# A change to a kernel

A Trainium2 kernel in raw Bass. Each change is traced through the code before it is run; then its result is given, and at the end why.

## The inputs

From the reference program:

~~~python
kernel_name = 'mk_xattn_ffn_d1_seqx_r8_f7d8eb'
~~~

The reference program's inputs, by name, type and shape:

~~~text
x: float32 [32, 56, 128]
ctx_1024: float32 [32, 1500, 128]
mask_BxSxS2_bf1: bool [32, 56, 1500]
L0_xattn_Wk: float32 [128, 128]
L0_xattn_bk: float32 [128]
L0_xattn_Wq: float32 [128, 128]
L0_xattn_bq: float32 [128]
L0_xattn_Wv: float32 [128, 128]
L0_xattn_bv: float32 [128]
L0_xattn_Wo: float32 [128, 128]
L0_xattn_bo: float32 [128]
L0_ffn_gate_w: float32 [128, 8]
L0_ffn_gate_b: float32 [8]
L0_ffn_w1: float32 [8, 128, 512]
L0_ffn_b1: float32 [8, 512]
L0_ffn_w2: float32 [8, 512, 128]
L0_ffn_b2: float32 [8, 128]
~~~

## The kernel

This version passes the check below. Parts that the changes do not touch are left out, as marked.

~~~python
from contextlib import ExitStack
import numpy as np
import concourse.bass as bass
from concourse import mybir
B, S, S2, D = 32, 56, 1500, 128
H, HD = 16, 8
E, FF, TOP_K = 8, 512, 2
CAP = int(1.25 * B * S / E)
SLOT_TILES, SLOT_TILE = 3, 96
SLOTS = SLOT_TILE * SLOT_TILES
PAD = 64
PAIRS = B // 2
GP = 2
GROUPS = PAIRS // GP
GT = GP * 2 * PAD
UNITS = 2 * PAIRS
KEYS = S + 1
HP = H // 2
SLAB, SLABS = 32, 4
SH = SLAB // HD
VW = 2 * (HD + 1)
FC = FF // 128
WEIGHT, TOKEN, LOWER = D, D + E, D + E + 1
REC = D + E + 2
RECS = 3
N_DST = TOP_K * PAIRS * 128
FAR = 8192.0
GONE = -1.0e30
CHUNKS = [(n, 4) for n in range(0, PAIRS, 4)]
KQ = 4
KCH = 25
N_KCH = S2 // KQ // KCH
WARM_START, WARM_SLOTS = 11, 20
CB_BEFORE, CB_VALID, CB_CAUSAL, CB_BASE, CB_ONE = 128, 256, 384, 384 + S, 384 + S + GP * E
CB = CB_ONE + 128
WQK_LAST, WQK_HEAD, WQK_EXPERT, WQK_TOKEN = 2 * D + 3, 2 * D + 3 + E, 2 * D + 3 + E + SH, 2 * D + 3 + 2 * E + SH
WQK = WQK_TOKEN + PAIRS
WVO_GATE, WVO_GB, WVO_BO = 2 * D, 2 * D + E, 2 * D + E + GP * E
WVO = WVO_BO + D
SCALE = float(1.0 / np.sqrt(np.float32(HD)))
def act_order():
    uses = [("k", 0), ("norm", 0), ("q", 0), ("norm", 1), ("qk", 1), ("v", 0), ("norm", 2), ("qk", 2)]
    for g in range(1, GROUPS + 3):
        for kind, t in (("norm", g + 2), ("moe", g - 3), ("v", g), ("y", g - 2), ("qk", g + 2)):
            if 0 <= t < GROUPS:
                uses.append((kind, t))
    return {use: i for i, use in enumerate(uses)}
def post_order():
    uses = [("kept", 0), ("mean", 0)]
    for g in range(1, GROUPS + 3):
        for kind, t in (("mix", 2 * (g - 2) + 1), ("gate", g - 3), ("wo", g - 2), ("rank", g - 3), ("mix", 2 * (g - 1))):
            if 0 <= t < (PAIRS if kind == "mix" else GROUPS):
                uses.append((kind, t))
    return {use: i for i, use in enumerate(uses)}
RING, POST = act_order(), post_order()
def wait(eng, sem, value):
    if value <= 0:
        return
    eng.wait_ge(sem, value)
def hold(eng, passed):
    eng.sem_inc(passed, 1)
def build(nc, x, ctx_t, ctx, mask, wqk, wvo, consts_b, w1, b1, w2, b2, out):
    f32, bf16, i32, u8 = mybir.dt.float32, mybir.dt.bfloat16, mybir.dt.int32, mybir.dt.uint8
    ALU, ACT, X = mybir.AluOpType, mybir.ActivationFunctionType, mybir.AxisListType.X
    add, sub, mult = ALU.add, ALU.subtract, ALU.mult
    with ExitStack() as stack:
        def sb(name, shape, dt=f32):
            return stack.enter_context(nc.sbuf_tensor(name, shape, dt))
        def sem(name):
            return stack.enter_context(nc.semaphore(name))
        def dram(name, shape, dt=f32):
            return nc.dram_tensor(name, shape, dt, kind="Internal").ap()
        slots_d = dram("slots_d", (E * SLOTS, REC))
        choice_d = dram("choice_d", (N_DST, D))
        sums_d = dram("sums_d", (KQ * B, D))
        ident = sb("ident", [128, 128])
        warm = sb("warm", [128, 512], bf16)
        cb = sb("cb", [128, CB], bf16)
        ident_b, before, valid = cb[:, 0:128], cb[:, CB_BEFORE:CB_BEFORE + 128], cb[:, CB_VALID:CB_VALID + 128]
        causal, base_row, one_row_b = cb[:, CB_CAUSAL:CB_CAUSAL + S], cb[0:1, CB_BASE:CB_BASE + GP * E], cb[0:1, CB_ONE:CB]
        wqk_s = sb("wqk_s", [128, WQK])
        bk_s, bv_s = wqk_s[:, 2 * D + 1:2 * D + 2], wqk_s[:, 2 * D + 2:2 * D + 3]
        last_slot, head_of = wqk_s[:, WQK_LAST:WQK_LAST + E], wqk_s[:, WQK_HEAD:WQK_HEAD + SH]
        expert_no, token = wqk_s[:, WQK_EXPERT:WQK_EXPERT + E], wqk_s[:, WQK_TOKEN:WQK]
        bqs = sb("bqs", [128, 1])
        bk_head = sb("bk_head", [128, SH])
        minus_half, minus_one = sb("minus_half", [128, GP]), sb("minus_one", [128, GP])
# ... lines 88 to 90 left out
        b1_s = sb("b1_s", [128, E, FC])
        b2_s = sb("b2_s", [128, E, D])
# ... lines 93 to 98 left out
        bias = sb("bias", [128, PAIRS, PAD], bf16)
# ... lines 100 to 128 left out
        earlier = sb("earlier", [128, E], bf16)
# ... lines 130 to 132 left out
        slot_i = [sb(f"slot_i{i}", [128, TOP_K, GP], i32) for i in range(2)]
        w1_s = sb("w1_s", [128, E, FF])
        w2_s = sb("w2_s", [128, E, FC, D])
        xg = sb("xg", [SLOT_TILE, E, SLOT_TILES, REC])
        xgT = [sb(f"xgT{i}", [128, SLOTS]) for i in range(2)]
        hid = [sb(f"hid{i}", [128, FC, SLOTS]) for i in range(2)]
        b2w = sb("b2w", [SLOT_TILE, SLOT_TILES, D])
        ow = [sb(f"ow{i}", [SLOT_TILE, SLOT_TILES, D]) for i in range(2)]
        dst_i = [sb(f"dst_i{i}", [SLOT_TILE, SLOT_TILES], i32) for i in range(2)]
        upper = sb("upper", [SLOT_TILE, SLOT_TILES])
        zeros = sb("zeros", [128, E * SLOTS // 128, REC])
        chosen = sb("chosen", [128, TOP_K, PAIRS, D])
        score_p = stack.enter_context(nc.psum_tensor("score_p", [128, 2, 512], f32))
        bank = [score_p[:, i, :] for i in range(2)]
        bank += [stack.enter_context(nc.psum_tensor(f"bank{i}", [128, 512], f32)) for i in range(2, 8)]
# ... lines 148 to 154 left out
        passed = {n: sem(f"passed_{n}") for n in ("dve", "pool", "act")}
# ... lines 156 to 170 left out
        disp_out = [sem(f"disp_out{i}") for i in range(RECS)]
        w1_in, w2_in = sem("w1_in"), sem("w2_in")
        xg_in = [sem(f"xg_in{e}") for e in range(E)]
        xgT_d, xgT_ev, up_d, hid_a, hid_v = (sem(n) for n in ("xgT_d", "xgT_ev", "up_d", "hid_a", "hid_v"))
        down_d, b2w_d, upper_d, dst_d, ow_d = (sem(n) for n in ("down_d", "b2w_d", "upper_d", "dst_d", "ow_d"))
        comb_out = [sem(f"comb_out{i}") for i in range(2)]
        lower_in = sem("lower_in")
        upper_in = [sem(f"upper_in{c}") for c in range(len(CHUNKS))]
        lower_add, out_d, out_out = (sem(n) for n in ("lower_add", "out_d", "out_out"))
        block = stack.enter_context(nc.Block())
        slots_v = slots_d.rearrange("(e t p) r -> e p t r", t=SLOT_TILES, p=SLOT_TILE)
        choice_v = choice_d.rearrange("(k p n) d -> p k n d", k=TOP_K, p=128)
        w1v = w1.rearrange("e d f -> d e f")
        w2v = w2.rearrange("e (f p) d -> p e f d", p=128)
        def ring(kind, t):
            return ring_b[RING[kind, t] % 2]
        def filled(kind, t):
            return RING[kind, t] + 1
        def post(kind, t):
            return post_b[POST[kind, t] % 2]
        def posted(kind, t):
            return POST[kind, t] + 1
        def tile_in(sems, t):
            return sems[min(t, 2)]
        def down(e, t):
            if e == E - 1:
                return bank[(4, 5, 7)[t]][0:SLOT_TILE, 0:D]
            return bank[6 + e % 2][0:SLOT_TILE, D * t:D * (t + 1)]
        def load_upper(eng, c):
            n, size = CHUNKS[c]
            eng.dma_start(chosen[:, 1, n:n + size], choice_v[:, 1, n:n + size]).then_inc(upper_in[c], 16)
        def store(eng, c):
            n, size = CHUNKS[c]
            eng.wait_ge(out_d, c + 1)
            eng.dma_start(out[:, n:n + size, :], x2[:, n:n + size, :]).then_inc(out_out, 16)
        @block.sync
        def _(sp):
            sp.dma_start(xs[:, 0:GP, :], x[:, 0:GP, :]).then_inc(x_in[0], 16)
            sp.dma_start(ctxT[:, 0:2 * GP], ctx_t[:, 0:2 * GP]).then_inc(ctx_in[0], 16)
            sp.dma_start(xs[:, GP:2 * GP, :], x[:, GP:2 * GP, :]).then_inc(x_in[1], 16)
            sp.dma_start(ctxT[:, 2 * GP:4 * GP], ctx_t[:, 2 * GP:4 * GP]).then_inc(ctx_in[1], 16)
            sp.dma_start(xs[:, 2 * GP:, :], x[:, 2 * GP:, :]).then_inc(x_in[2], 16)
            sp.dma_start(ctxT[:, 4 * GP:], ctx_t[:, 4 * GP:]).then_inc(ctx_in[2], 16)
            sp.wait_ge(empties_done, 2)
            sp.wait_ge(wvo_in, 16)
            sp.dma_start(slots_d.rearrange("(p a) r -> p a r", p=128), zeros[:]).then_inc(slots_cleared, 16)
            for k in range(TOP_K):
                sp.dma_start(choice_v[:, k], chosen[:, 0]).then_inc(choices_cleared, 16)
            sp.dma_start(b1_s[:], b1).then_inc(wb_in, 16)
            sp.dma_start(b2_s[:], b2.partition_broadcast(128).rearrange("p (e d) -> p e d", e=E)).then_inc(wb_in, 16)
            sp.dma_start(w1_s[:], w1v).then_inc(w1_in, 16)
            sp.dma_start(w2_s[:], w2v).then_inc(w2_in, 16)
            for i in range(RECS):
                uses = len(range(i, GROUPS, RECS))
                sp.wait_ge(disp_out[i], 16 * TOP_K * GP * uses)
            for e in range(E):
                sp.dma_start(xg[:, e], slots_v[e]).then_inc(xg_in[e], 16)
            sp.wait_ge(comb_out[0], 16 * SLOT_TILES * 4)
            sp.wait_ge(comb_out[1], 16 * SLOT_TILES * 3)
            sp.dma_start(chosen[:, 0], choice_v[:, 0]).then_inc(lower_in, 16)
            sp.wait_ge(comb_out[1], 16 * SLOT_TILES * 4)
            for c in (0, 2):
                load_upper(sp, c)
            for c in (0, 2):
                store(sp, c)
            sp.wait_ge(out_out, 16 * len(CHUNKS))
            sp.wait_ge(slots_cleared, 16)
            sp.wait_ge(choices_cleared, 16 * TOP_K)
        @block.gpsimd
        def _(pool):
            gp = nc.gpsimd
            gp.memset(ident[:], 0.0).then_inc(const_step, 1)
            gp.memset(minus_half[:], -0.5).then_inc(const_step, 1)
            pool.wait_ge(const_step, 2)
            gp.affine_select(out=ident[:], in_=ident[:], compare_op=ALU.not_equal, fill=1.0, base=0,
                             pattern=[[-1, 128]], channel_multiplier=1).then_inc(ident_done, 1)
            gp.memset(minus_one[:], -1.0).then_inc(const_step, 1)
            gp.memset(mean[:], 0.0).then_inc(const_step, 1)
            gp.memset(earlier[:], 0.0).then_inc(earlier_d, 1)
            for i in range(2):
                gp.memset(vals[i][:], 0.0).then_inc(vals_clear, 1)
            def power1(t):
                pool.wait_ge(ve1_d, t + 1)
                wait(pool, xn_d, GP * t)
                gp.tensor_tensor(rs1[:], ve1[:], minus_half[:], ALU.pow).then_inc(rs1_d, 1)
# ... lines 256 to 280 left out
            def add_tokens(t):
                wait(pool, disp_out[t % RECS], 16 * TOP_K * GP * (t // RECS))
                gp.tensor_copy(rec[t % RECS][:, :, TOKEN], token[:, GP * t:GP * (t + 1)]).then_inc(token_d, 1)
            def power2(t):
                pool.wait_ge(ve2_d, t + 1)
                wait(pool, xn2_d, GP * t)
                gp.tensor_tensor(rs2[:], ve2[:], minus_half[:], ALU.pow).then_inc(rs2_d, 1)
# ... lines 288 to 301 left out
            def count(t):
                pool.wait_ge(post_d, posted("rank", t))
                for p in range(GP):
                    pool.wait_ge(earlier_d, GP * t + p + 1)
                    gp.tensor_tensor(earlier[:], earlier[:], taken[:, p, :], add).then_inc(earlier_d, 1)
# ... lines 307 to 321 left out
            def add_bo(t):
                gp.tensor_tensor(x2[:, GP * t:GP * (t + 1), :], xs[:, GP * t:GP * (t + 1), :],
                                 bo_s.unsqueeze(1).broadcast_to([128, GP, D]), add).then_inc(xbo_d, 1)
# ... lines 325 to 347 left out
                if g < 3:
                    for t in range(3 * g, min(3 * g + 3, GROUPS)):
                        add_bo(t)
            def send(e, i):
                if e == 0:
                    pool.wait_ge(choices_cleared, 16 * TOP_K)
                pool.wait_ge(dst_d, e + 1)
                for t in range(SLOT_TILES):
                    pool.wait_ge(ow_d, SLOT_TILES * e + t + 1)
                    hold(pool, passed["pool"])
                    gp.indirect_dma_start(
                        out=choice_d, out_offset=bass.IndirectOffsetOnAxis(ap=dst_i[i][:, t:t + 1], axis=0),
                        in_=ow[i][:, t, :], in_offset=None, bounds_check=N_DST - 1,
                        oob_is_err=False).then_inc(comb_out[i], 16)
            for e in range(E):
                send(e, e % 2)
        @block.scalar
        def _(act):
            sc = nc.scalar
            act.dma_start(wqk_s[:], wqk).then_inc(wqk_in, 16)
            act.dma_start(m8[:], mask).then_inc(mask_in, 16)
            act.dma_start(cb[:], consts_b).then_inc(consts_in, 16)
            act.dma_start(wvo_s[:], wvo).then_inc(wvo_in, 16)
            act.wait_ge(one_done, 1)
            sc.activation(rows_kept[:], one_row[0:1, 0:1], ACT.Exp).then_inc(table_in, 1)
            def normalise(t):
                act.wait_ge(nb1_d, t + 1)
                if t:
                    act.wait_ge(ring_d, filled("norm", t - 1))
                for p in range(GP):
                    sc.activation(xn[:, p, :], xs[:, GP * t + p, :], ACT.Identity, bias=nb1[:, p:p + 1],
                                  scale=rs1[:, p:p + 1]).then_inc(xn_d, 1)
            def empty_queries(kind, t):
                act.wait_ge(ring_d, filled(kind, t))
                wait(act, score_d, GP * (t - 1))
                return sc.activation(queries[t % 2][:], ring(kind, t)[:, 0:GT], ACT.Identity, bias=bqs[:], scale=SCALE)
            def empty_keys(kind, t, first):
                act.wait_ge(ring_d, filled(kind, t))
                wait(act, score_d, GP * (t - 1))
                for h in range(SH):
                    last = sc.activation(head_keys[t % 2][:, h, :].rearrange("p (b k) -> p b k", k=PAD)[:, :, 0:S],
                                         ring(kind, t)[:, first:first + 2 * GP * S].rearrange("p (b k) -> p b k", k=S),
                                         ACT.Identity, bias=bk_head[:, h:h + 1], scale=head_of[:, h:h + 1])
                return last
            def empty_qk(t):
                empty_queries("qk", t)
                empty_keys("qk", t, GT).then_inc(ring_ev, 1)
            def empty_norm(t):
                act.wait_ge(ring_d, filled("norm", t))
                if t:
                    act.wait_ge(ring_d, filled("qk" if t > 1 else "q", t - 1))
                sc.activation(xnT[:], ring("norm", t)[:, 0:GT], ACT.Copy).then_inc(ring_ev, 1)
# ... lines 400 to 412 left out
            def empty_y(t):
                act.wait_ge(ring_d, filled("y", t))
                if t:
                    act.wait_ge(post_d, posted("wo", t - 1))
                sc.activation(yT[:], ring("y", t)[:, 0:GT], ACT.Identity, bias=bv_s).then_inc(ring_ev, 1)
            def empty_moe(t):
                act.wait_ge(ring_d, filled("moe", t))
                if t:
                    act.wait_ge(post_d, posted("gate", t - 1))
                sc.activation(xn2T[:], ring("moe", t)[:, 0:GT], ACT.Copy).then_inc(ring_ev, 1)
            def exponential(n):
                if not 0 <= n < PAIRS:
                    return
                act.wait_ge(sub_d, n + 1)
                heads = probs[n % GP][:, :, 0:KEYS]
                sc.activation(heads, heads, ACT.Exp).then_inc(exp_d, 1)
            def evacuate(u):
                if not 0 <= u < UNITS:
                    return
                n, i = u // 2, u % 2
                act.wait_ge(probT_d, u + 1)
                if n >= 2:
                    act.wait_ge(post_d, posted("mix", n - 2))
                sc.activation(probsT[n % GP][:, 4 * i:4 * i + 4, :].rearrange("a h q -> a (h q)"), probT_b[i][:],
                              ACT.Copy).then_inc(probT_ev, 1)
            def ratios(t):
                act.wait_ge(gap_d, t + 1)
                wait(act, weigh_d, t)
                sc.activation(ratio[:], gap[:], ACT.Exp).then_inc(ratio_d, 1)
# ... lines 442 to 482 left out
                if 0 <= g + 3 < GROUPS:
                    empty_norm(g + 3)
            act.wait_ge(wb_in, 32)
            def expert(e, i):
                act.wait_ge(xgT_d, e + 1)
                sc.activation(xgT[i][:], bank[4 + i][:, 0:SLOTS], ACT.Copy).then_inc(xgT_ev, 1)
                for f in (0, 2):
                    act.wait_ge(up_d, FC * e + f + 1)
                    sc.activation(hid[i][:, f, :], bank[f][:, 0:SLOTS], ACT.Relu, bias=b1_s[:, e, f:f + 1])\
                        .then_inc(hid_a, 1)
            for e in range(E):
                expert(e, e % 2)
            act.wait_ge(comb_out[1], 16 * SLOT_TILES * 4)
            for c in (1, 3):
                load_upper(act, c)
            for c in (1, 3):
                store(act, c)
        @block.vector
        def _(dve):
            ve = nc.vector
            def stats(first, tiles, stat, mv, stat_d, mv_d, done):
                for p in range(GP):
                    ve.bn_stats(stat[:, p, :], tiles[:, first + p, :]).then_inc(stat_d, 1)
                dve.wait_ge(stat_d, done + GP)
                hold(dve, passed["dve"])
                for p in range(GP):
                    ve.bn_aggr(mv[:, p, :], stat[:, p, :]).then_inc(mv_d, 1)
                dve.wait_ge(mv_d, done + GP)
            def statistics1(t):
                dve.wait_ge(tile_in(x_in, t), 16)
                hold(dve, passed["dve"])
                stats(GP * t, xs, stat1, mv1[t % 2], stat1_d, mv1_d, GP * t)
                wait(dve, rs1_d, t)
                ve.tensor_scalar(ve1[:], mv1[t % 2][:, :, 1], 1e-5, None, add).then_inc(ve1_d, 1)
            def shift1(t):
                dve.wait_ge(rs1_d, t + 1)
                wait(dve, xn_d, GP * t)
                ve.scalar_tensor_tensor(nb1[:], mv1[t % 2][:, :, 0], -1.0, rs1[:], mult, mult).then_inc(nb1_d, 1)
            def keep(tiles, step):
                n = tiles.stop - tiles.start
                ve.tensor_tensor(mc[:, tiles, :], m8[:, tiles, :], causal.unsqueeze(1).broadcast_to([128, n, S]), mult)\
                    .then_inc(bias_step, 1)
                dve.wait_ge(bias_step, step + 1)
                ve.reduce_max(some[:, tiles], mc[:, tiles, :], X).then_inc(bias_step, 1)
# ... lines 527 to 537 left out
            def divide(n):
                t, p = n // GP, n % GP
                dve.wait_ge(post_d, posted("mix", n))
                heads = post("mix", n)[:, 0:HP * VW].rearrange("q (h d) -> q h d", d=HD + 1)
                ve.reciprocal(rden[:, p, :], heads[:, :, HD]).then_inc(rden_d, 1)
                dve.wait_ge(rden_d, n + 1)
                if t:
                    dve.wait_ge(ring_d, filled("y", t - 1))
                ve.tensor_tensor(y[:, p, :].rearrange("q (h d) -> q h d", d=HD), heads[:, :, 0:HD],
                                 rden[:, p, :].unsqueeze(2).broadcast_to([128, H, HD]), mult).then_inc(post_read, 1)
            def residual(t):
                dve.wait_ge(xbo_d, t + 1)
                dve.wait_ge(post_d, posted("wo", t))
                tiles = x2[:, GP * t:GP * (t + 1), :].rearrange("q p d -> q (p d)")
                ve.tensor_tensor(tiles, tiles, post("wo", t)[:, 0:GT], add).then_inc(post_read, 1)
            def statistics2(t):
                dve.wait_ge(post_read, posted("wo", t))
                hold(dve, passed["dve"])
                stats(GP * t, x2, stat2, mv2[t % 2], stat2_d, mv2_d, GP * t)
                wait(dve, rs2_d, t)
                ve.tensor_scalar(ve2[:], mv2[t % 2][:, :, 1], 1e-5, None, add).then_inc(ve2_d, 1)
            def records(t):
                dve.wait_ge(rs2_d, t + 1)
                wait(dve, disp_out[t % RECS], 16 * TOP_K * GP * (t // RECS))
                hold(dve, passed["dve"])
                for p in range(GP):
                    ve.tensor_scalar(rec[t % RECS][:, p, 0:D], x2[:, GP * t + p, :], mv2[t % 2][:, p, 0:1], rs2[:, p:p + 1],
                                     sub, mult).then_inc(xn2_d, 1)
# ... lines 566 to 587 left out
            def slots(t):
# ... lines 589 to 600 left out
                with nc.allow_low_precision(reason="slots are whole numbers, summed in float32"):
                    ve.reduce_sum(slot_i[t % 2][:], slot_k[:], X).then_inc(slot_d, 1)
            def mean_column(batches, last):
                dve.wait_ge(post_d, posted("mean", 0))
                ve.tensor_copy(ctxT[:, batches, S], post("mean", 0)[:, batches]).then_inc(meanT_ev, 1)
                if last:
                    dve.wait_ge(meanT_ev, 2)
                    dve.sem_inc(post_read, 1)
# ... lines 609 to 615 left out
            for i in range(2):
                ve.memset(vals[i][0:PAD, :, :, HD], 1.0)
                last = ve.memset(vals[i][PAD:128, :, :, VW - 1], 1.0)
            last.then_inc(vals_clear, 1)
            statistics1(0)
            dve.wait_ge(wqk_in, 16)
            ve.tensor_scalar(bqs[:], wqk_s[:, 2 * D:2 * D + 1], SCALE, None, mult).then_inc(bqs_done, 1)
            ve.tensor_scalar(bk_head[:], head_of, bk_s, None, mult).then_inc(bk_head_done, 1)
            shift1(0)
            dve.wait_ge(mask_in, 16)
            dve.wait_ge(consts_in, 16)
            keep(slice(0, GP), 0)
            ve.tensor_scalar(bias[:, 0:GP, 0:S], mc[:, 0:GP, :], -1.0, -GONE, add, mult).then_inc(bias_done, 1)
            dve.wait_ge(bias_step, 2)
            ve.tensor_scalar(bias[:, 0:GP, S], some[:, 0:GP], GONE, None, mult).then_inc(bias_done, 1)
            statistics1(1)
            keep(slice(GP, PAIRS), 2)
            dve.wait_ge(bias_step, 4)
            ve.tensor_scalar(bias[:, GP:, S], some[:, GP:], GONE, None, mult).then_inc(bias_gone, 1)
            shift1(1)
            softmax(0)
# ... lines 637 to 669 left out
                    statistics1(g + 4)
                if 0 <= g - 1 < GROUPS:
                    divide(GP * (g - 1))
            def expert(e, i):
                for f in (1, 3):
                    dve.wait_ge(up_d, FC * e + f + 1)
                    ve.tensor_scalar(hid[i][:, f, :], bank[f][:, 0:SLOTS], b1_s[:, e, f:f + 1], 0.0, add, ALU.max)\
                        .then_inc(hid_v, 1)
                dve.wait_ge(xg_in[e], 16)
                wait(dve, comb_out[i], 16 * SLOT_TILES * (e // 2))
                ve.tensor_scalar(upper[:], xg[:, e, :, LOWER], e - 0.5, float(PAIRS * 128), ALU.is_lt, mult)\
                    .then_inc(upper_d, 1)
                dve.wait_ge(upper_d, e + 1)
                ve.tensor_tensor(dst_i[i][:], upper[:], xg[:, e, :, TOKEN], add).then_inc(dst_d, 1)
                wait(dve, ow_d, SLOT_TILES * e)
                ve.tensor_tensor(b2w[:], b2_s[0:SLOT_TILE, e, :].unsqueeze(1).broadcast_to([SLOT_TILE, SLOT_TILES, D]),
                                 xg[:, e, :, WEIGHT + e].unsqueeze(2).broadcast_to([SLOT_TILE, SLOT_TILES, D]), mult)\
                    .then_inc(b2w_d, 1)
                dve.wait_ge(b2w_d, e + 1)
                for t in range(SLOT_TILES):
                    dve.wait_ge(down_d, SLOT_TILES * e + (t + 1 if e == E - 1 else SLOT_TILES))
                    ve.scalar_tensor_tensor(ow[i][:, t, :], down(e, t), xg[:, e, t, WEIGHT + e:WEIGHT + e + 1], b2w[:, t, :],
                                            mult, add).then_inc(ow_d, 1)
            dve.wait_ge(wb_in, 32)
            for e in range(E):
                expert(e, e % 2)
            dve.wait_ge(lower_in, 16)
            for c, (n, size) in enumerate(CHUNKS):
                tiles = x2[:, n:n + size, :]
                ve.tensor_tensor(tiles, tiles, chosen[:, 0, n:n + size, :], add).then_inc(lower_add, 1)
            for c, (n, size) in enumerate(CHUNKS):
                dve.wait_ge(upper_in[c], 16)
                dve.wait_ge(lower_add, c + 1)
                tiles = x2[:, n:n + size, :]
                ve.tensor_tensor(tiles, tiles, chosen[:, 1, n:n + size, :], add).then_inc(out_d, 1)
        @block.tensor
        def _(pe):
            mm, tr = nc.tensor.matmul, nc.tensor.transpose
            def take_ring(kind, t):
                wait(pe, ring_ev, RING[kind, t] - 1)
                return ring(kind, t)
            def take_post(kind, t):
                wait(pe, post_read, POST[kind, t] - 1)
                return post(kind, t)
            def transposes(to, tiles):
                for p in range(GP):
                    last = tr(to[:, 128 * p:128 * (p + 1)], tiles[:, p, 0:D], ident[:])
                return last
            def keep_warm(n):
                for _ in range(n):
                    mm(bank[0], warm[:, 0:128], warm[:], start=True, stop=True)
            def norm(t):
                pe.wait_ge(xn_d, GP * (t + 1))
                transposes(take_ring("norm", t), xn).then_inc(ring_d, 1)
            def project_queries(to):
                return mm(to[:, 0:GT], wqk_s[:, 0:D], xnT[:], start=True, stop=True)
            def project_keys(to, t, first):
                pe.wait_ge(tile_in(ctx_in, t), 16)
                return mm(to[:, first:first + 2 * GP * S], wqk_s[:, D:2 * D], ctxT[:, 2 * GP * t:2 * GP * (t + 1), 0:S],
                          start=True, stop=True)
            def project(t):
                pe.wait_ge(ring_ev, filled("norm", t))
                to = take_ring("qk", t)
                project_queries(to)
                project_keys(to, t, GT).then_inc(ring_d, 1)
# ... lines 735 to 744 left out
            def score_heads(i):
                return score_b[i].rearrange("q (h k) -> q h k", k=PAD)[:, :, 0:KEYS]
            def lay_bias(n, i, heads):
                mm(score_heads(i)[:, heads, :], ident_b,
                   bias[:, n, 0:KEYS].unsqueeze(1).broadcast_to([128, heads.stop - heads.start, KEYS]),
                   start=True, stop=False, skip_group_check=True)
# ... lines 751 to 805 left out
            def turn_y(t):
                pe.wait_ge(post_read, posted("mix", GP * t + 1))
                transposes(take_ring("y", t), y).then_inc(ring_d, 1)
            def turn_moe(t):
                pe.wait_ge(xn2_d, GP * (t + 1))
                transposes(take_ring("moe", t), rec[t % RECS]).then_inc(ring_d, 1)
            def output(t):
                pe.wait_ge(ring_ev, filled("y", t))
                to = take_post("wo", t)
                for p in range(GP):
                    last = mm(to[:, 128 * p:128 * (p + 1)], yT[:, 128 * p:128 * (p + 1)], wvo_s[:, D:2 * D],
                              start=True, stop=True)
                last.then_inc(post_d, 1)
# ... lines 819 to 882 left out
            def transpose_slots(e, i):
                pe.wait_ge(xg_in[e], 16)
                wait(pe, xgT_ev, e - 1)
                for t in range(SLOT_TILES):
                    last = tr(bank[4 + i][:, SLOT_TILE * t:SLOT_TILE * (t + 1)], xg[:, e, t, 0:D],
                              ident[0:SLOT_TILE, 0:SLOT_TILE])
                last.then_inc(xgT_d, 1)
            def expert(e, i):
                if e == 0:
                    pe.wait_ge(w1_in, 16)
                pe.wait_ge(xgT_ev, e + 1)
                wait(pe, hid_a, 2 * e)
                wait(pe, hid_v, 2 * e)
                for f in range(FC):
                    mm(bank[f][:, 0:SLOTS], w1_s[:, e, 128 * f:128 * (f + 1)], xgT[i][:], start=True, stop=True)\
                        .then_inc(up_d, 1)
                if e + 1 < E:
                    transpose_slots(e + 1, 1 - i)
                if e == 0:
                    pe.wait_ge(w2_in, 16)
                wait(pe, ow_d, SLOT_TILES * (e - 1))
                if e < E - 1:
                    for f in range(FC):
                        pe.wait_ge(hid_v if f % 2 else hid_a, 2 * e + 1 + f // 2)
                        for t in range(SLOT_TILES):
                            last = mm(down(e, t), hid[i][:, f, SLOT_TILE * t:SLOT_TILE * (t + 1)], w2_s[:, e, f, :],
                                      start=(f == 0 and t == 0), stop=(f == FC - 1), skip_group_check=True)
                            if f == FC - 1:
                                last.then_inc(down_d, 1)
                else:
                    for t in range(SLOT_TILES):
                        for f in range(FC):
                            if t == 0:
                                pe.wait_ge(hid_v if f % 2 else hid_a, 2 * e + 1 + f // 2)
                            last = mm(down(e, t), hid[i][:, f, SLOT_TILE * t:SLOT_TILE * (t + 1)], w2_s[:, e, f, :],
                                      start=(f == 0), stop=(f == FC - 1))
                        last.then_inc(down_d, 1)
            keep_warm(WARM_SLOTS)
            transpose_slots(0, 0)
            for e in range(E):
                expert(e, e % 2)
def kernel(x, ctx_1024, mask_BxSxS2_bf1, L0_xattn_Wk, L0_xattn_bk, L0_xattn_Wq, L0_xattn_bq, L0_xattn_Wv,
           L0_xattn_bv, L0_xattn_Wo, L0_xattn_bo, L0_ffn_gate_w, L0_ffn_gate_b, L0_ffn_w1, L0_ffn_b1,
           L0_ffn_w2, L0_ffn_b2):
    import concourse.bacc as bacc
    from concourse.bass_utils import run_bass_kernel_spmd
    def by_pair(a):
        a = np.asarray(a)
        padded = np.zeros((B, PAD, a.shape[2]), a.dtype)
        padded[:, 0:S] = a
        return padded.reshape(PAIRS, 2, PAD, a.shape[2]).transpose(1, 2, 0, 3).reshape(2 * PAD, PAIRS, a.shape[2])
    ctx_1024 = np.asarray(ctx_1024)
    ctx_t = np.zeros((D, B, PAD), ctx_1024.dtype)
    ctx_t[:, :, 0:S] = ctx_1024[:, 0:S].transpose(2, 0, 1)
    p, c = np.arange(128)[:, None], np.arange(128)[None, :]
    row_ok = p % PAD < S
    base = SLOTS * np.arange(E)[None, :]
    wqk = np.concatenate([np.asarray(L0_xattn_Wq), np.asarray(L0_xattn_Wk), np.asarray(L0_xattn_bq)[:, None],
                          np.asarray(L0_xattn_bk)[:, None], np.asarray(L0_xattn_bv)[:, None],
                          np.where(row_ok, base + CAP - 0.5, -FAR), p % SLAB // HD == np.arange(SH)[None, :],
                          np.broadcast_to(np.arange(E)[None, :], (128, E)),
                          p * PAIRS + np.arange(PAIRS)[None, :]], 1).astype(np.float32)
    wvo = np.concatenate([np.asarray(L0_xattn_Wv), np.asarray(L0_xattn_Wo), np.asarray(L0_ffn_gate_w),
                          np.broadcast_to(np.tile(np.asarray(L0_ffn_gate_b), GP), (128, GP * E)),
                          np.broadcast_to(np.asarray(L0_xattn_bo), (128, D))], 1)
    consts_b = np.concatenate([p == c, (c > p) & row_ok, (c >= 0) & row_ok, np.arange(S)[None, :] <= p % PAD,
                               np.broadcast_to(np.tile(base, GP), (128, GP * E)), np.ones((128, 128))], 1)\
        .astype(mybir.dt.np(mybir.dt.bfloat16))
    arrays = {
        "x": by_pair(x), "ctx_t": ctx_t, "ctx": ctx_1024,
        "mask": by_pair(np.asarray(mask_BxSxS2_bf1)[:, :, 0:S].view(np.uint8)),
        "wqk": wqk, "wvo": wvo, "consts_b": consts_b,
        "w1": np.asarray(L0_ffn_w1),
        "b1": np.asarray(L0_ffn_b1).reshape(E, FC, 128).transpose(2, 0, 1),
        "w2": np.asarray(L0_ffn_w2), "b2": np.asarray(L0_ffn_b2).reshape(E * D),
    }
    nc = bacc.Bacc("TRN2", target_bir_lowering=False, num_devices=1)
    ins, feed = [], {}
    for name, a in arrays.items():
        a = np.ascontiguousarray(a)
        feed[f"{name}_in"] = a
        ins.append(nc.dram_tensor(f"{name}_in", a.shape, mybir.dt.from_np(a.dtype), kind="ExternalInput").ap())
    out = nc.dram_tensor("out", (128, PAIRS, D), mybir.dt.float32, kind="ExternalOutput").ap()
    build(nc, *ins, out)
    rows = run_bass_kernel_spmd(nc, [feed], core_ids=[0]).results[0]["out"]
    return np.ascontiguousarray(rows.reshape(2, PAD, PAIRS, D).transpose(2, 0, 1, 3).reshape(B, PAD, D)[:, 0:S])
~~~

## The check

Each version is built for the chip and then run in the instruction-level simulator with its race detector on. The run must end, and the outputs must be finite and agree with the reference within bounds. A version can fail by a data race, a semaphore race, a deadlock, NaN or inf, wrong values, a read of memory that it has not written, or a refusal by the build. The simulator fills memory that was never written with NaN and refuses most reads of bytes that still belong to an earlier tile. The race detector takes semaphore waits and drains, with what follows from them, as order. Queue order serves between TensorE's matmuls and transposes, except in the row-tile case below; on another engine it does not order a compute instruction's write after an earlier compute instruction's read, whatever the distance. It also counts as data races, when nothing orders them, two engines on one PSUM bank and 32-partition quadrant, reads included; two matmuls from different row tiles of one tiling mode into one bank and quadrant; and two Pool instructions in which different Q7 cores both read or both write the same 16 partitions, the cores being counted from each operand's start partition. A wait on an engine's compute instruction covers its earlier compute instructions. Most reads of SBUF or PSUM bytes last written under another tensor's name are refused, padding included.

## Change 1, to the kernel above

~~~diff
--- before.py
+++ after.py
@@ -6,8 +6,10 @@
 H, HD = 16, 8
 E, FF, TOP_K = 8, 512, 2
 CAP = int(1.25 * B * S / E)
-SLOT_TILES, SLOT_TILE = 3, 96
-SLOTS = SLOT_TILE * SLOT_TILES
+FULL, REST, STACK = 2, 32, 4
+SLOTS = 128 * FULL + REST
+STACKS, RESTS = E // STACK, E // STACK + 1
+HIDS = STACK + 1
 PAD = 64
 PAIRS = B // 2
 GP = 2
@@ -34,7 +36,8 @@
 CB_BEFORE, CB_VALID, CB_CAUSAL, CB_BASE, CB_ONE = 128, 256, 384, 384 + S, 384 + S + GP * E
 CB = CB_ONE + 128
 WQK_LAST, WQK_HEAD, WQK_EXPERT, WQK_TOKEN = 2 * D + 3, 2 * D + 3 + E, 2 * D + 3 + E + SH, 2 * D + 3 + 2 * E + SH
-WQK = WQK_TOKEN + PAIRS
+WQK_ROW, WQK_OWN = WQK_TOKEN + PAIRS, WQK_TOKEN + PAIRS + RESTS
+WQK = WQK_OWN + RESTS * STACK
 WVO_GATE, WVO_GB, WVO_BO = 2 * D, 2 * D + E, 2 * D + E + GP * E
 WVO = WVO_BO + D
 SCALE = float(1.0 / np.sqrt(np.float32(HD)))
@@ -81,7 +84,8 @@
         wqk_s = sb("wqk_s", [128, WQK])
         bk_s, bv_s = wqk_s[:, 2 * D + 1:2 * D + 2], wqk_s[:, 2 * D + 2:2 * D + 3]
         last_slot, head_of = wqk_s[:, WQK_LAST:WQK_LAST + E], wqk_s[:, WQK_HEAD:WQK_HEAD + SH]
-        expert_no, token = wqk_s[:, WQK_EXPERT:WQK_EXPERT + E], wqk_s[:, WQK_TOKEN:WQK]
+        expert_no, token = wqk_s[:, WQK_EXPERT:WQK_EXPERT + E], wqk_s[:, WQK_TOKEN:WQK_TOKEN + PAIRS]
+        row_expert, own_expert = wqk_s[:, WQK_ROW:WQK_ROW + RESTS], wqk_s[:, WQK_OWN:WQK].rearrange("p (k c) -> p k c", c=STACK)
         bqs = sb("bqs", [128, 1])
         bk_head = sb("bk_head", [128, SH])
         minus_half, minus_one = sb("minus_half", [128, GP]), sb("minus_one", [128, GP])
@@ -133,13 +137,18 @@
         slot_i = [sb(f"slot_i{i}", [128, TOP_K, GP], i32) for i in range(2)]
         w1_s = sb("w1_s", [128, E, FF])
         w2_s = sb("w2_s", [128, E, FC, D])
-        xg = sb("xg", [SLOT_TILE, E, SLOT_TILES, REC])
-        xgT = [sb(f"xgT{i}", [128, SLOTS]) for i in range(2)]
-        hid = [sb(f"hid{i}", [128, FC, SLOTS]) for i in range(2)]
-        b2w = sb("b2w", [SLOT_TILE, SLOT_TILES, D])
-        ow = [sb(f"ow{i}", [SLOT_TILE, SLOT_TILES, D]) for i in range(2)]
-        dst_i = [sb(f"dst_i{i}", [SLOT_TILE, SLOT_TILES], i32) for i in range(2)]
-        upper = sb("upper", [SLOT_TILE, SLOT_TILES])
+        xg = sb("xg", [128, E, FULL, REC])
+        xr = sb("xr", [128, RESTS, REC])
+        xgT = sb("xgT", [128, E, SLOTS])
+        hid = [sb(f"hid{i}", [128, FC, SLOTS]) for i in range(HIDS)]
+        b2w = sb("b2w", [128, FULL, D])
+        ow = [sb(f"ow{i}", [128, FULL, D]) for i in range(2)]
+        dst_i = [sb(f"dst_i{i}", [128, FULL], i32) for i in range(2)]
+        upper = sb("upper", [128, FULL])
+        b2_rest = sb("b2_rest", [128, RESTS, D])
+        rest_own, rest_upper = sb("rest_own", [128, RESTS, STACK]), sb("rest_upper", [128, RESTS])
+        rest_w, rest_i = sb("rest_w", [128, RESTS]), sb("rest_i", [128, RESTS], i32)
+        rest_b2w, rest_ow = sb("rest_b2w", [128, RESTS, D]), sb("rest_ow", [128, RESTS, D])
         zeros = sb("zeros", [128, E * SLOTS // 128, REC])
         chosen = sb("chosen", [128, TOP_K, PAIRS, D])
         score_p = stack.enter_context(nc.psum_tensor("score_p", [128, 2, 512], f32))
@@ -173,12 +182,14 @@
         xg_in = [sem(f"xg_in{e}") for e in range(E)]
         xgT_d, xgT_ev, up_d, hid_a, hid_v = (sem(n) for n in ("xgT_d", "xgT_ev", "up_d", "hid_a", "hid_v"))
         down_d, b2w_d, upper_d, dst_d, ow_d = (sem(n) for n in ("down_d", "b2w_d", "upper_d", "dst_d", "ow_d"))
+        xr_in, xrT_d, xrT_ev, rest_step, rest_set, rest_down_d, rest_ow_d, b2_rest_in = (
+            sem(n) for n in ("xr_in", "xrT_d", "xrT_ev", "rest_step", "rest_set", "rest_down_d", "rest_ow_d", "b2_rest_in"))
         comb_out = [sem(f"comb_out{i}") for i in range(2)]
+        rest_clear, comb_rest, comb_last = sem("rest_clear"), sem("comb_rest"), sem("comb_last")
         lower_in = sem("lower_in")
         upper_in = [sem(f"upper_in{c}") for c in range(len(CHUNKS))]
         lower_add, out_d, out_out = (sem(n) for n in ("lower_add", "out_d", "out_out"))
         block = stack.enter_context(nc.Block())
-        slots_v = slots_d.rearrange("(e t p) r -> e p t r", t=SLOT_TILES, p=SLOT_TILE)
         choice_v = choice_d.rearrange("(k p n) d -> p k n d", k=TOP_K, p=128)
         w1v = w1.rearrange("e d f -> d e f")
         w2v = w2.rearrange("e (f p) d -> p e f d", p=128)
@@ -194,8 +205,12 @@
             return sems[min(t, 2)]
         def down(e, t):
             if e == E - 1:
-                return bank[(4, 5, 7)[t]][0:SLOT_TILE, 0:D]
-            return bank[6 + e % 2][0:SLOT_TILE, D * t:D * (t + 1)]
+                return bank[(4, 5)[t]][:, 0:D]
+            return bank[6 + e % 2][:, D * t:D * (t + 1)]
+        def rest_places():
+            return [(e // STACK, e % STACK, e) for e in range(E)] + [(STACKS, 0, E - 1)]
+        def down_rest(k):
+            return bank[(4, 7, 7)[k]][:, 0:D]
         def load_upper(eng, c):
             n, size = CHUNKS[c]
             eng.dma_start(chosen[:, 1, n:n + size], choice_v[:, 1, n:n + size]).then_inc(upper_in[c], 16)
@@ -218,17 +233,24 @@
                 sp.dma_start(choice_v[:, k], chosen[:, 0]).then_inc(choices_cleared, 16)
             sp.dma_start(b1_s[:], b1).then_inc(wb_in, 16)
             sp.dma_start(b2_s[:], b2.partition_broadcast(128).rearrange("p (e d) -> p e d", e=E)).then_inc(wb_in, 16)
+            sp.wait_ge(rest_clear, 2)
+            for k, c, e in rest_places():
+                sp.dma_start(b2_rest[REST * c:REST * (c + 1), k, :], b2[D * e:D * (e + 1)].partition_broadcast(REST))\
+                    .then_inc(b2_rest_in, 16)
             sp.dma_start(w1_s[:], w1v).then_inc(w1_in, 16)
             sp.dma_start(w2_s[:], w2v).then_inc(w2_in, 16)
             for i in range(RECS):
                 uses = len(range(i, GROUPS, RECS))
                 sp.wait_ge(disp_out[i], 16 * TOP_K * GP * uses)
             for e in range(E):
-                sp.dma_start(xg[:, e], slots_v[e]).then_inc(xg_in[e], 16)
-            sp.wait_ge(comb_out[0], 16 * SLOT_TILES * 4)
-            sp.wait_ge(comb_out[1], 16 * SLOT_TILES * 3)
+                sp.dma_start(xg[:, e], slots_d[SLOTS * e:SLOTS * e + 128 * FULL].rearrange("(t p) r -> p t r", p=128))\
+                    .then_inc(xg_in[e], 16)
+            sp.wait_ge(comb_out[0], 16 * FULL * 4)
+            sp.wait_ge(comb_out[1], 16 * FULL * 3)
+            sp.wait_ge(comb_rest, 16 * 2)
             sp.dma_start(chosen[:, 0], choice_v[:, 0]).then_inc(lower_in, 16)
-            sp.wait_ge(comb_out[1], 16 * SLOT_TILES * 4)
+            sp.wait_ge(comb_out[1], 16 * FULL * 4)
+            sp.wait_ge(comb_last, 16)
             for c in (0, 2):
                 load_upper(sp, c)
             for c in (0, 2):
@@ -348,19 +370,28 @@
                 if g < 3:
                     for t in range(3 * g, min(3 * g + 3, GROUPS)):
                         add_bo(t)
+            def scatter_results(rows, where, sem):
+                hold(pool, passed["pool"])
+                gp.indirect_dma_start(out=choice_d, out_offset=bass.IndirectOffsetOnAxis(ap=where, axis=0), in_=rows,
+                                      in_offset=None, bounds_check=N_DST - 1, oob_is_err=False).then_inc(sem, 16)
             def send(e, i):
                 if e == 0:
                     pool.wait_ge(choices_cleared, 16 * TOP_K)
                 pool.wait_ge(dst_d, e + 1)
-                for t in range(SLOT_TILES):
-                    pool.wait_ge(ow_d, SLOT_TILES * e + t + 1)
-                    hold(pool, passed["pool"])
-                    gp.indirect_dma_start(
-                        out=choice_d, out_offset=bass.IndirectOffsetOnAxis(ap=dst_i[i][:, t:t + 1], axis=0),
-                        in_=ow[i][:, t, :], in_offset=None, bounds_check=N_DST - 1,
-                        oob_is_err=False).then_inc(comb_out[i], 16)
-            for e in range(E):
+                for t in range(FULL):
+                    pool.wait_ge(ow_d, FULL * e + t + 1)
+                    scatter_results(ow[i][:, t, :], dst_i[i][:, t:t + 1], comb_out[i])
+            def send_rest(k, rows, done, sem):
+                pool.wait_ge(rest_set, 1)
+                pool.wait_ge(rest_ow_d, done)
+                scatter_results(rest_ow[rows, k, :], rest_i[rows, k:k + 1], sem)
+            for e in range(E - 1):
                 send(e, e % 2)
+                if e == STACK:
+                    send_rest(0, slice(0, 128), 1, comb_rest)
+            send_rest(1, slice(0, 128 - REST), 2, comb_rest)
+            send(E - 1, (E - 1) % 2)
+            send_rest(2, slice(0, REST), 3, comb_last)
         @block.scalar
         def _(act):
             sc = nc.scalar
@@ -483,16 +514,30 @@
                 if 0 <= g + 3 < GROUPS:
                     empty_norm(g + 3)
             act.wait_ge(wb_in, 32)
+            for i in range(RECS):
+                act.wait_ge(disp_out[i], 16 * TOP_K * GP * len(range(i, GROUPS, RECS)))
+            for k, c, e in rest_places():
+                first = SLOTS * e + 128 * FULL
+                act.dma_start(xr[REST * c:REST * (c + 1), k], slots_d[first:first + REST]).then_inc(xr_in, 16)
+            def empty_rest(k):
+                act.wait_ge(xrT_d, k + 1)
+                sc.activation(xgT[:, STACK * k:STACK * (k + 1), 128 * FULL:SLOTS],
+                              bank[6][:, 128 * k:128 * (k + 1)].rearrange("d (c r) -> d c r", r=REST), ACT.Copy)\
+                    .then_inc(xrT_ev, 1)
             def expert(e, i):
                 act.wait_ge(xgT_d, e + 1)
-                sc.activation(xgT[i][:], bank[4 + i][:, 0:SLOTS], ACT.Copy).then_inc(xgT_ev, 1)
+                sc.activation(xgT[:, e, 0:128 * FULL], bank[4 + i][:, 0:128 * FULL], ACT.Copy).then_inc(xgT_ev, 1)
+                if e == 0:
+                    empty_rest(0)
+                    empty_rest(1)
                 for f in (0, 2):
                     act.wait_ge(up_d, FC * e + f + 1)
-                    sc.activation(hid[i][:, f, :], bank[f][:, 0:SLOTS], ACT.Relu, bias=b1_s[:, e, f:f + 1])\
+                    sc.activation(hid[e % HIDS][:, f, :], bank[f][:, 0:SLOTS], ACT.Relu, bias=b1_s[:, e, f:f + 1])\
                         .then_inc(hid_a, 1)
             for e in range(E):
                 expert(e, e % 2)
-            act.wait_ge(comb_out[1], 16 * SLOT_TILES * 4)
+            act.wait_ge(comb_out[1], 16 * FULL * 4)
+            act.wait_ge(comb_last, 16)
             for c in (1, 3):
                 load_upper(act, c)
             for c in (1, 3):
@@ -617,6 +662,8 @@
                 ve.memset(vals[i][0:PAD, :, :, HD], 1.0)
                 last = ve.memset(vals[i][PAD:128, :, :, VW - 1], 1.0)
             last.then_inc(vals_clear, 1)
+            ve.memset(xr[:, STACKS, :], 0.0).then_inc(rest_clear, 1)
+            ve.memset(b2_rest[:, STACKS, :], 0.0).then_inc(rest_clear, 1)
             statistics1(0)
             dve.wait_ge(wqk_in, 16)
             ve.tensor_scalar(bqs[:], wqk_s[:, 2 * D:2 * D + 1], SCALE, None, mult).then_inc(bqs_done, 1)
@@ -670,29 +717,56 @@
                     statistics1(g + 4)
                 if 0 <= g - 1 < GROUPS:
                     divide(GP * (g - 1))
+            def set_rest():
+                dve.wait_ge(xr_in, 16 * (E + 1))
+                dve.wait_ge(b2_rest_in, 16 * (E + 1))
+                for k in range(RESTS):
+                    first = WEIGHT + STACK * min(k, STACKS - 1)
+                    ve.tensor_tensor(rest_own[:, k, :], xr[:, k, first:first + STACK], own_expert[:, k, :], mult)\
+                        .then_inc(rest_step, 1)
+                ve.tensor_tensor(rest_upper[:], xr[:, :, LOWER], row_expert, ALU.is_lt).then_inc(rest_step, 1)
+                dve.wait_ge(rest_step, RESTS + 1)
+                ve.reduce_sum(rest_w[:], rest_own[:], X).then_inc(rest_step, 1)
+                ve.scalar_tensor_tensor(rest_i[:], rest_upper[:], float(PAIRS * 128), xr[:, :, TOKEN], mult, add)\
+                    .then_inc(rest_set, 1)
+                dve.wait_ge(rest_step, RESTS + 2)
+                ve.tensor_tensor(rest_b2w[:], b2_rest[:], rest_w[:].unsqueeze(2).broadcast_to([128, RESTS, D]), mult)\
+                    .then_inc(rest_step, 1)
+            def weigh_rest(k, rows, done):
+                dve.wait_ge(rest_down_d, done)
+                dve.wait_ge(rest_step, RESTS + 3)
+                ve.scalar_tensor_tensor(rest_ow[rows, k, :], down_rest(k)[rows, :], rest_w[rows, k:k + 1], rest_b2w[rows, k, :],
+                                        mult, add).then_inc(rest_ow_d, 1)
             def expert(e, i):
                 for f in (1, 3):
                     dve.wait_ge(up_d, FC * e + f + 1)
-                    ve.tensor_scalar(hid[i][:, f, :], bank[f][:, 0:SLOTS], b1_s[:, e, f:f + 1], 0.0, add, ALU.max)\
+                    ve.tensor_scalar(hid[e % HIDS][:, f, :], bank[f][:, 0:SLOTS], b1_s[:, e, f:f + 1], 0.0, add, ALU.max)\
                         .then_inc(hid_v, 1)
                 dve.wait_ge(xg_in[e], 16)
-                wait(dve, comb_out[i], 16 * SLOT_TILES * (e // 2))
+                wait(dve, comb_out[i], 16 * FULL * (e // 2))
                 ve.tensor_scalar(upper[:], xg[:, e, :, LOWER], e - 0.5, float(PAIRS * 128), ALU.is_lt, mult)\
                     .then_inc(upper_d, 1)
                 dve.wait_ge(upper_d, e + 1)
                 ve.tensor_tensor(dst_i[i][:], upper[:], xg[:, e, :, TOKEN], add).then_inc(dst_d, 1)
-                wait(dve, ow_d, SLOT_TILES * e)
-                ve.tensor_tensor(b2w[:], b2_s[0:SLOT_TILE, e, :].unsqueeze(1).broadcast_to([SLOT_TILE, SLOT_TILES, D]),
-                                 xg[:, e, :, WEIGHT + e].unsqueeze(2).broadcast_to([SLOT_TILE, SLOT_TILES, D]), mult)\
-                    .then_inc(b2w_d, 1)
+                wait(dve, ow_d, FULL * e)
+                ve.tensor_tensor(b2w[:], b2_s[:, e, :].unsqueeze(1).broadcast_to([128, FULL, D]),
+                                 xg[:, e, :, WEIGHT + e].unsqueeze(2).broadcast_to([128, FULL, D]), mult).then_inc(b2w_d, 1)
                 dve.wait_ge(b2w_d, e + 1)
-                for t in range(SLOT_TILES):
-                    dve.wait_ge(down_d, SLOT_TILES * e + (t + 1 if e == E - 1 else SLOT_TILES))
+                if e == STACK:
+                    weigh_rest(0, slice(0, 128), 1)
+                if e == E - 1:
+                    weigh_rest(1, slice(0, 128 - REST), 2)
+                for t in range(FULL):
+                    dve.wait_ge(down_d, FULL * e + (t + 1 if e == E - 1 else FULL))
                     ve.scalar_tensor_tensor(ow[i][:, t, :], down(e, t), xg[:, e, t, WEIGHT + e:WEIGHT + e + 1], b2w[:, t, :],
                                             mult, add).then_inc(ow_d, 1)
+                if e == E - 1:
+                    weigh_rest(2, slice(0, REST), 3)
             dve.wait_ge(wb_in, 32)
             for e in range(E):
                 expert(e, e % 2)
+                if e == 0:
+                    set_rest()
             dve.wait_ge(lower_in, 16)
             for c, (n, size) in enumerate(CHUNKS):
                 tiles = x2[:, n:n + size, :]
@@ -883,42 +957,64 @@
             def transpose_slots(e, i):
                 pe.wait_ge(xg_in[e], 16)
                 wait(pe, xgT_ev, e - 1)
-                for t in range(SLOT_TILES):
-                    last = tr(bank[4 + i][:, SLOT_TILE * t:SLOT_TILE * (t + 1)], xg[:, e, t, 0:D],
-                              ident[0:SLOT_TILE, 0:SLOT_TILE])
+                if e == STACK + 2:
+                    pe.wait_ge(rest_ow_d, 1)
+                for t in range(FULL):
+                    last = tr(bank[4 + i][:, 128 * t:128 * (t + 1)], xg[:, e, t, 0:D], ident[:])
                 last.then_inc(xgT_d, 1)
+            def transpose_rest():
+                pe.wait_ge(xr_in, 16 * (E + 1))
+                for k in range(STACKS):
+                    tr(bank[6][:, 128 * k:128 * (k + 1)], xr[:, k, 0:D], ident[:]).then_inc(xrT_d, 1)
+            def rest(k, experts):
+                for f in range(FC):
+                    for c, e in enumerate(experts):
+                        last = mm(down_rest(k)[REST * c:REST * (c + 1), :], hid[e % HIDS][:, f, 128 * FULL:SLOTS],
+                                  w2_s[:, e, f, :], start=(f == 0), stop=(f == FC - 1), skip_group_check=True)
+                last.then_inc(rest_down_d, 1)
+            def relu_done(e, f):
+                pe.wait_ge(hid_v if f % 2 else hid_a, 2 * e + 1 + f // 2)
             def expert(e, i):
                 if e == 0:
                     pe.wait_ge(w1_in, 16)
+                    pe.wait_ge(xrT_ev, STACKS)
                 pe.wait_ge(xgT_ev, e + 1)
                 wait(pe, hid_a, 2 * e)
                 wait(pe, hid_v, 2 * e)
                 for f in range(FC):
-                    mm(bank[f][:, 0:SLOTS], w1_s[:, e, 128 * f:128 * (f + 1)], xgT[i][:], start=True, stop=True)\
+                    mm(bank[f][:, 0:SLOTS], w1_s[:, e, 128 * f:128 * (f + 1)], xgT[:, e, :], start=True, stop=True)\
                         .then_inc(up_d, 1)
                 if e + 1 < E:
                     transpose_slots(e + 1, 1 - i)
+                if e == STACK:
+                    rest(0, range(STACK))
+                if e == E - 1:
+                    pe.wait_ge(ow_d, FULL * (e - 1))
+                    rest(1, range(STACK, E - 1))
                 if e == 0:
                     pe.wait_ge(w2_in, 16)
-                wait(pe, ow_d, SLOT_TILES * (e - 1))
+                wait(pe, ow_d, FULL * (e - 1))
                 if e < E - 1:
                     for f in range(FC):
-                        pe.wait_ge(hid_v if f % 2 else hid_a, 2 * e + 1 + f // 2)
-                        for t in range(SLOT_TILES):
-                            last = mm(down(e, t), hid[i][:, f, SLOT_TILE * t:SLOT_TILE * (t + 1)], w2_s[:, e, f, :],
+                        relu_done(e, f)
+                        for t in range(FULL):
+                            last = mm(down(e, t), hid[e % HIDS][:, f, 128 * t:128 * (t + 1)], w2_s[:, e, f, :],
                                       start=(f == 0 and t == 0), stop=(f == FC - 1), skip_group_check=True)
                             if f == FC - 1:
                                 last.then_inc(down_d, 1)
                 else:
-                    for t in range(SLOT_TILES):
+                    for t in range(FULL):
                         for f in range(FC):
                             if t == 0:
-                                pe.wait_ge(hid_v if f % 2 else hid_a, 2 * e + 1 + f // 2)
-                            last = mm(down(e, t), hid[i][:, f, SLOT_TILE * t:SLOT_TILE * (t + 1)], w2_s[:, e, f, :],
+                                relu_done(e, f)
+                            last = mm(down(e, t), hid[e % HIDS][:, f, 128 * t:128 * (t + 1)], w2_s[:, e, f, :],
                                       start=(f == 0), stop=(f == FC - 1))
                         last.then_inc(down_d, 1)
+                    pe.wait_ge(rest_ow_d, 2)
+                    rest(2, (E - 1,))
             keep_warm(WARM_SLOTS)
             transpose_slots(0, 0)
+            transpose_rest()
             for e in range(E):
                 expert(e, e % 2)
 def kernel(x, ctx_1024, mask_BxSxS2_bf1, L0_xattn_Wk, L0_xattn_bk, L0_xattn_Wq, L0_xattn_bq, L0_xattn_Wv,
@@ -941,7 +1037,10 @@
                           np.asarray(L0_xattn_bk)[:, None], np.asarray(L0_xattn_bv)[:, None],
                           np.where(row_ok, base + CAP - 0.5, -FAR), p % SLAB // HD == np.arange(SH)[None, :],
                           np.broadcast_to(np.arange(E)[None, :], (128, E)),
-                          p * PAIRS + np.arange(PAIRS)[None, :]], 1).astype(np.float32)
+                          p * PAIRS + np.arange(PAIRS)[None, :],
+                          np.minimum([[0, STACK, E - 1]] + p // REST, E - 1) - 0.5,
+                          np.concatenate([p // REST == np.arange(STACK)[None, :]] * STACKS
+                                         + [c[:, 0:STACK] + 0 * p == STACK - 1], 1)], 1).astype(np.float32)
     wvo = np.concatenate([np.asarray(L0_xattn_Wv), np.asarray(L0_xattn_Wo), np.asarray(L0_ffn_gate_w),
                           np.broadcast_to(np.tile(np.asarray(L0_ffn_gate_b), GP), (128, GP * E)),
                           np.broadcast_to(np.asarray(L0_xattn_bo), (128, D))], 1)
~~~

### Trace

1. The diff, hunk by hunk.
 - Constants: `FULL, REST, STACK = 2, 32, 4`, `SLOTS = 288`, `STACKS = 2`, `RESTS = 3`, `HIDS = 5`. `WQK` grows by 3 + 12 columns.
 - Views `token`, `row_expert`, `own_expert` of `wqk_s`.
 - SBUF: `xg` is now [128, 8, 2, 138]. `xr`, `b2_rest` and the `rest_*` tensors are new. `xgT` holds all experts and `hid` has five buffers.
 - Semaphores: eight named `xr_in` to `b2_rest_in`, plus `rest_clear`, `comb_rest`, `comb_last`.
 - Helpers: `down` on banks 4, 5, 6, 7; `down_rest` on banks 4, 7, 7; `rest_places`.
 - SP: nine `b2_rest` loads, `xg` loads of 256 rows, waits on `comb_rest` and `comb_last`.
 - Pool: `scatter_results`, `send_rest`.
 - ACT: nine `xr` loads, `empty_rest` on bank 6, `hid[e % HIDS]`.
 - DVE: two memsets, `set_rest`, `weigh_rest`.
 - PE: 128-wide transposes, `transpose_rest` into bank 6, `rest`.
 - Host: 15 more `wqk` columns.

2. Shapes. 128*2 + 32 = 288, and 8*288/128 = 18, so `slots_d` and `zeros` keep their sizes. `CAP` is 280, below 288. The host adds 3 columns for `row_expert` and 4+4+4 for `own_expert`, matching `WQK_OWN + RESTS * STACK`. The value for k=0, p=40 is 1 - 0.5, which equals `e - 0.5` for expert 1. Agrees.

3. Space. `xg` falls 4416 bytes, `xr` adds 1656, `xgT` adds 6912, `hid` adds 13824, `b2w` and `ow` fall 1536, and the three D-wide rest tensors add 4608. Growth is about 21 KB per partition. The total cannot be formed, because many allocations are left out.

4. Who writes `xr` before it is read? `ve.memset(xr[:, STACKS, :], 0.0)` fills k=2. The nine ACT loads fill k=0 and k=1 on all 128 partitions and rows 0:32 of k=2. Could the load of k=2 race the memset? ACT first waits for every `disp_out`. Those scatters carry records that DVE computed after the memset (`records` on DVE, `xn2_d`). The scatter body is left out, but its data depends on that. The `b2_rest` loads follow `sp.wait_ge(rest_clear, 2)`. Both `xr_in` and `b2_rest_in` are waited only at 16*9 = 144, their full totals. Closed.

5. `set_rest`. The three `rest_own` products and `rest_upper` bring `rest_step` to 4, which is waited as `RESTS + 1`. `reduce_sum` makes it 5, waited before `rest_b2w`, which makes it 6. `weigh_rest` waits for 6. For k=2, `first` is `WEIGHT + 4` and `own_expert` picks column 3, so expert 7. Closed.

6. Bank 6 at the start of the FFN. `transpose_rest` waits `pe.wait_ge(xr_in, 16 * (E + 1))`, then issues
 `tr(bank[6][:, 128 * k:128 * (k + 1)], xr[:, k, 0:D], ident[:]).then_inc(xrT_d, 1)`
 for k=0 and k=1. Earlier users of bank 6 lie in parts left out. Attention results feed the records behind `disp_out`, so their readers come earlier through data dependence.

7. The reader is `empty_rest(k)`: `act.wait_ge(xrT_d, k + 1)`, then an activation from `bank[6][:, 128 * k:128 * (k + 1)]`. With k=0 the wait is met at 1, when only the first transpose has completed. Is the second transpose ordered against this read? PE sends it directly after the first with no wait between. ACT has waited only for `xgT_d >= 1`, which comes before `transpose_rest`, and `xrT_d >= 1`. PE next waits on ACT at `pe.wait_ge(xrT_ev, STACKS)` in expert 0, after both transposes.

8. So PE may write columns 128:256 of bank 6 on all four quadrants while ACT reads columns 0:128 of the same bank on all four. The columns differ, but the Trainium skill's page "PSUM — Partial Sum Buffer" says a different address in the same bank and quadrant still collides. The check counts it too. Could ACT's earlier work shift it? The `xgT` copy of expert 0 may delay ACT, but time is not a semaphore edge, and none of the waits covers the second transpose. The ordinary `down` path shows the contrast: when its two tiles share a bank, DVE waits for `FULL * e + FULL`, both matmuls. Here the threshold is 1 of 2. This stays open as a fault.

9. `down_rest(0)` is bank 4 at expert 4. Bank 4 held the transposes of expert 4, read by ACT before `xgT_ev >= 5`, which PE waited for. It is refilled by `transpose_slots(6, 0)`, after `pe.wait_ge(rest_ow_d, 1)`. DVE reads it in `weigh_rest(0, ..., 1)` after `rest_down_d >= 1`. Closed.

10. `down_rest(1)` is bank 7 at expert 7. `pe.wait_ge(ow_d, FULL * (e - 1))` is 12, so expert 5's reads of bank 7 are done. Experts 4, 5, 6 write partitions 0:96. `rest(2, (7,))` follows `rest_ow_d >= 2`, so DVE has read them. Each member has `start` at f=0 on its own quadrant, so one start does not clear another's bits. Closed.

11. `hid` reuse. Experts 0 to 3 sit in buffers 0 to 3 until `rest(0)` in expert 4. Buffer 0 is rewritten in expert 5 after `up_d` at least 21, which PE raises after `rest(0)`. Expert 7 uses buffer 2, while `rest(1)` reads 4, 0, 1. Closed.

12. Deadlock. At expert 4, DVE waits for `rest_down_d` 1, which PE issues before waiting `ow_d` 6, already given by experts 0 to 2. At expert 7, PE waits `ow_d` 12, `rest(1)` follows, DVE weighs it, and the last tiles follow; PE then waits `rest_ow_d` 2, which DVE gives before its `down` reads. Pool takes results in DVE's order: rest 0 after expert 4, rest 1 before expert 7, rest 2 last. No cycle.

13. Scatters and final loads. SP waits `comb_rest` at 32, `comb_out[1]` at 128 and `comb_last` at 16. ACT waits only `comb_out[1]` and `comb_last` before `load_upper`. Its order after the second `comb_rest` scatter rests on Pool's queue, while the Trainium skill's page "DMA: Bandwidth & Descriptors" says DMAs on one queue are not ordered in completion. A secondary risk, possibly also a race, and later than bank 6.

14. Weighing. The build shows no illegal operand, the counters balance and no deadlock appears. The missing edge in steps 7 and 8 exists on every schedule: the second bank 6 transpose has no order with `empty_rest(0)`. It is met before any rest result is used. The forecast is a data race in the form of a PSUM bank conflict between TensorE and ScalarE.

Verdict before the run: it fails with a data race (chance of passing: 8 in 100).

### Result

The version failed with a data race.

~~~text
PsumBankConflict: PSUM bank conflict (core 0): Activation READ(bank6) and the earlier PE WRITE(bank6) both use PSUM bank 6, partitions 0-31, and nothing orders them: the earlier instruction is PE instruction #813 and engine Activation is only synchronized with PE instructions through #812.
Prior Instruction I-3023 :  PE Matmult out=[dt.float32@bank6_set+128:[[512, 128], [1, 128]]] in=[dt.float32@ident_set:[[128, 128], [1, 128]], dt.float32@xr_set+138:[[414, 128], [1, 128]]] start_tensor_calc=True stop_tensor_calc=True is_transpose=True tile_size=(128, 128) tile_position=(0, 0)  update:S[xrT_d]++1
Current Instruction I-1037 : ACT Activation wait:S[xrT_d]>=1 out=[dt.float32@xgT_set+256:[[2304, 128], [288, 4], [1, 32]]] in=[dt.float32@bank6_set:[[512, 128], [1, 128]], 0, 1, 0] func=ActivationFunctionType.Copy  update:S[xrT_ev]++1
~~~

## Trying a fix

Steps 7 and 8 found this fault. PE instruction #813, the transpose at `bank6_set+128`, is k=1; the Activation read at `bank6_set` waits for `xrT_d` at 1, so it covers PE only through #812. `empty_rest` must wait for both transposes; the other printed shared-bank reads already do.

~~~diff
--- before.py
+++ after.py
@@ -521,5 +521,5 @@
                 act.dma_start(xr[REST * c:REST * (c + 1), k], slots_d[first:first + REST]).then_inc(xr_in, 16)
             def empty_rest(k):
-                act.wait_ge(xrT_d, k + 1)
+                act.wait_ge(xrT_d, STACKS)
                 sc.activation(xgT[:, STACK * k:STACK * (k + 1), 128 * FULL:SLOTS],
                               bank[6][:, 128 * k:128 * (k + 1)].rearrange("d (c r) -> d c r", r=REST), ACT.Copy)\
~~~

`xrT_d` reaches exactly 2, and neither transpose waits on ACT, so PE reaches `xrT_ev` only after both and no cycle forms. Both reads of bank 6 then follow both writes. No space changes. The remaining risk is a fault that this one hid, above all ACT's upper loads without a `comb_rest` wait; the original likewise let a later Pool scatter's full count stand for earlier ones, which makes that less likely. Chance of passing: 84 in 100.

The patched version passed the check.

The pass confirms that waiting for both transposes removes the conflict; on a chip the patched version was not run. It cures the fault and gives up only emptying the first half while the second is written. One remark in the forecast is loose enough to be false: "neither transpose waits on ACT". `transpose_rest` waits for `xr_in`, raised by loads that ACT issues; ACT issues them before `empty_rest`, so no cycle follows.

## Why change 1 failed

The rule is in the check's text and in the Trainium skill's page "PSUM — Partial Sum Buffer": two engines are kept apart by bank and quadrant, not by address. Before the change, ACT read a bank of slot transposes only after `last.then_inc(xgT_d, 1)`, which follows every write to it. A chip can be harmed too: colliding reads mostly return wrong data. Whether these two accesses would overlap in time was not run.

The trace in hindsight. The forecast was right. Steps 7 and 8 decided it. One remark in step 12 is inexact: Pool does not take every result in DVE's order, because DVE weighs rest 0 before expert 4's tiles while Pool sends it after them; `rest_ow_d` is already 1 when Pool reaches that send, because Pool has by then waited for expert 4's `ow_d`, which DVE raises later, so the finding of no cycle stands. Step 6 rested partly on left-out lines for earlier users of bank 6, and step 4 on the left-out scatter body. Step 3 could form no space total; the build reached the simulator, which settles that doubt.

Step 13 made too much of its second risk. The patched version still has no ACT wait on `comb_rest`, and it passes. The page that step 13 names also says that a DMA issued from GpSimd gets an increment from all 16 engines, each landing after that engine's earlier writes. The full count of a later Pool scatter therefore speaks for the earlier ones as well, as it already did for `comb_out[0]` before the change.

To carry over. When another engine reads a PSUM bank that TensorE writes more than once, check for every write to the same bank and quadrants that the read is ordered after it or that it is ordered after the read, even if the columns are disjoint.
